# A change to a kernel

A Trainium2 kernel in raw Bass. Each change is traced through the code before it is run; then its result is given, and at the end why.

## The inputs

From the reference program:

~~~python
kernel_name = 'mk_xattn_ffn_d1_seqx_r8_3459d7'
~~~

The reference program's inputs, by name, type and shape:

~~~text
x: float32 [4, 256, 256]
ctx_512: float32 [4, 64, 64]
L0_xattn_Wq: float32 [2048, 256]
L0_xattn_w_kc_q: float32 [16, 128, 192]
L0_xattn_w_kc_kv: float32 [16, 128, 64]
L0_xattn_W_qr: float32 [16, 192, 64]
L0_xattn_W_kr: float32 [16, 64, 64]
L0_xattn_Wo: float32 [256, 2048]
L0_ffn_router_weight: float32 [64, 256]
L0_ffn_e_bias: float32 [64]
L0_ffn_w_gate: float32 [64, 256, 88]
L0_ffn_w_up: float32 [64, 256, 88]
L0_ffn_w_down: float32 [64, 88, 256]
L0_ffn_sh_gate: float32 [256, 88]
L0_ffn_sh_up: float32 [256, 88]
L0_ffn_sh_down: float32 [88, 256]
~~~

## The kernel

This version passes the check below.

~~~python
import concourse.bass as bass
from concourse import mybir
from contextlib import ExitStack
P = 128
BATCH, SEQ, DIM = 4, 256, 256
TOK = BATCH * SEQ
TILES = TOK // P
TPB = SEQ // P
KEYS, DC = 64, 64
HEADS, HK, DQ, RK = 16, 128, 192, 64
PAIRS = HEADS // 2
QC = 2
QP = DQ // QC
CH = DIM // P
EXP, GRP, EPG = 64, 8, 8
TOPG, TOPK, FF = 4, 8, 88
CAP = 128
SCALE = 2.5
EPS = 1e-5
OUTS = 4
WARM = 3
NSUM = 4
TABLE = [m % 4 if m < 48 else m % 3 if m < 60 else m % 2 for m in range(EXP)]
CLOSING = (3, 2, 0, 1)
BIG = 3.0e38
PICKED = 2048.0
FAR = CAP - PICKED
NOROW = 2.0 * EXP * CAP
ROW = DIM + EXP + 4
C_NUM = DIM + EXP
C_IDENT = 0
C_KEY = C_IDENT + P
C_TOK = C_KEY + EXP
C_COS = C_TOK + TILES
C_SIN = C_COS + DC
C_TRI = C_SIN + DC
C_ALL = C_TRI + P
def program(nc, a, out, dbg):
    f32, f16, u32 = mybir.dt.float32, mybir.dt.float16, mybir.dt.uint32
    ALU, ACT, AX = mybir.AluOpType, mybir.ActivationFunctionType, mybir.AxisListType
    ctx = ExitStack()
    with ctx:
        def sb(name, shape, dt=f32):
            return ctx.enter_context(nc.sbuf_tensor(name, shape, dt))
        def sem(name):
            return ctx.enter_context(nc.semaphore(name))
        xe_table = nc.dram_tensor("xe_table", (EXP * CAP, ROW), f32, kind="Internal").ap()
        sums = [nc.dram_tensor(f"sums{s}", (TOK + CAP, DIM), f32, kind="Internal").ap() for s in range(NSUM)]
        const = sb("const", [P, C_ALL])
        x = sb("x", [P, TILES, DIM])
        hn = sb("hn", [P, TILES, ROW])
        hnT = sb("hnT", [P, CH, TOK])
        bd = sb("bd", [P, BATCH, 2, KEYS])
        g_sb = sb("g_sb", [P, CH, BATCH, PAIRS, P])
        v_sb = sb("v_sb", [P, BATCH, PAIRS, DIM])
        region = sb("region", [P, 26624])
        small = sb("small", [P, 2048])
        near16 = sb("near16", [P, P], f16)
        ones16 = sb("ones16", [P, P], f16)
        def view(base, off, *dims):
            n = 1
            for d in dims:
                n *= d
            ap = base[:, off:off + n]
            if len(dims) == 2:
                ap = ap.rearrange("p (a b) -> p a b", b=dims[1])
            if len(dims) == 3:
                ap = ap.rearrange("p (a b c) -> p a b c", b=dims[1], c=dims[2])
            if len(dims) == 4:
                ap = ap.rearrange("p (a b c d) -> p a b c d", b=dims[1], c=dims[2], d=dims[3])
            return ap
        wkcq = view(region, 0, HEADS, QC, HK)
        wqr = view(region, 4096, HEADS, QC, RK)
        wkr = view(region, 6144, PAIRS, 2, DC)
        a_sb = view(region, 8192, PAIRS, HK)
        e_sb = view(region, 10240, HEADS, DC)
        wkv = view(region, 11264, HEADS, DC)
        wq = view(region, 12288, HEADS, DIM)
        wo = view(region, 16384, HEADS, DIM)
        c_sb = view(region, 20480, PAIRS, DIM)
        f_sb = view(region, 22528, PAIRS, DIM)
        ctx_sb = view(region, 24576, 2, DC)
        kvr = view(region, 24704, 2, 2 * DC)
        kvt = view(region, 24960, 2, DC)
        p_sb = view(region, 4864, 2, HEADS * KEYS)
        pt_sb = view(region, 6912, 2, PAIRS, P)
        WG = EPG * CH * 2 * FF
        WD = EPG * DIM
        WSLOTS = 4
        w_at = [12288, 12288 + WG + WD, 0, WG + WD]
        wgu_sb = [view(region, o, EPG, CH, 2 * FF) for o in w_at]
        wdn_sb = [view(region, o + WG, EPG, DIM) for o in w_at]
        h_sh = view(region, 22016, TOK)
        empty = view(region, 26240 - ROW, ROW)
        zeros = view(region, 26240, DIM)
        g_flat = g_sb[:, :, :, :, :].rearrange("p a b c d -> p (a b c d)")
        v_flat = v_sb[:, :, :, :].rearrange("p a b c -> p (a b c)")
        XS = 3
        xe = [view(g_flat, s * GRP * ROW, GRP, ROW) for s in range(XS)]
        xt = [view(v_flat, s * 512, 2, CH, CAP) for s in range(2)]
        sg = [view(v_flat, 1024 + s * 256, 2, FF) for s in range(2)]
        hw = [view(v_flat, 1536 + s * 256, 2, FF) for s in range(2)]
        ht = [view(v_flat, 2048 + s * 256, 2, CAP) for s in range(2)]
        YS = 4
        ysb = [view(v_flat, 2560 + s * 512, 2, DIM) for s in range(YS)]
        sg_sh = view(v_flat, 4608, 512)
        SLOT = GRP * ROW
        acc = [view(g_flat, 2 * SLOT, TILES, DIM), view(g_flat, SLOT, TILES, DIM), view(g_flat, 0, TILES, DIM),
               view(v_flat, 5120, TILES, DIM)]
        at = [0]
        def take(*dims):
            n = 1
            for d in dims:
                n *= d
            v = view(small, at[0], *dims)
            at[0] += n
            return v
        rmax, rsum = take(2, HEADS), take(2, HEADS)
        stats, mv = take(TILES, 6), take(TILES, 2)
        veps, lnv, rs0, rs1, rstd = take(TILES), take(TILES), take(TILES), take(TILES), take(TILES)
        ebias = take(EXP)
        el, sc = take(EXP), take(EXP)
        s0 = take(EXP + 1)
        pair = take(GRP, EPG * (EPG - 1) // 2)
        gsum = take(2 * GRP)
        top4 = take(2 * 8)
        msk = take(EXP)
        rep = take(EXP + 1)
        top8, key8 = take(8), take(TOPK)
        wsum = take(TILES)
        key, keys = take(EXP), take(EXP)
        shw = view(region, 25536, 2 * CH, FF)
        shd = view(region, 24064, DIM)
        rw = view(region, 25216, CH, EXP)
        pick16 = region[:, 24320:24576].bitcast(f16).rearrange("p (t e) -> p t e", e=EXP)
        assert at[0] <= 2048
        rows8 = sb("rows8", [P, TILES * TOPK], u32)
        ident = const[:, C_IDENT:C_IDENT + P]
        bank = [ctx.enter_context(nc.psum_tensor(f"bank{i}", [P, 512], f32)) for i in range(8)]
        names = ("ld_const ld_x ld_ctx ld_wqr0 ld_wqr1 ld_wkr ld_wkcq0 ld_wkcq1 ld_wq0 ld_wq1 ld_wkv ld_wo ld_router ld_sh ld_empty "
                 "wkr_zero filled zeroed ctx_roped bd_zero zero_ok num_ok prep_mm prep_act prep_dve stats1 rstd1 hn1 "
                 "scores nmax expd probs pt pt_sb attn x_ok stats2 rstd2 hn2 "
                 "hn2T hn2T_sb logits elog pick slot_read rows weights spread "
                 "sh_gu sh_act sh_h sh_dn sh_added "
                 "tx xt_ok gu silu h th ht_ok dn y_ok "
                 "added outd d_chain a_chain small_ok").split()
        S = {n: sem(n) for n in names}
        s_w = [sem(f"ld_expert{s}") for s in range(WSLOTS)]
        s_xe = [[sem(f"ld_rows{s}_{pr}") for pr in range(4)] for s in range(XS)]
        s_sum = [sem(f"summed{s}") for s in range(NSUM)]
        s_acc = [[sem(f"ld_sums{s}_{q}") for q in range(OUTS)] for s in range(NSUM)]
        def sums_after(m, s):
            return 16 * TABLE[:max(m, 0)].count(s)
        block = ctx.enter_context(nc.Block())
        TPV = 2 * PAIRS
        items = ([("A", n) for n in range(2)] + [("K", 0)] + [("E", n) for n in range(2)]
                 + [("C", n) for n in range(4)] + [("G", n) for n in range(12)]
                 + [("H", n) for n in range(4)] + [("G", n) for n in range(12, 16)]
                 + [("F", n) for n in range(4)] + [("V", n) for n in range(TPV)])
        NI = len(items)
        NV = NI - 4 - TPV
        bank_of = [n % 8 if n < NV else 4 + (n - NV) % 4 for n in range(NI)]
        by_act = [n < 13 or n % 2 == 0 for n, it in enumerate(items[:NV])]
        by_act += [j % 3 == 0 for j in range(4 + TPV)]
        def out_by(n):
            a = sum(by_act[:n + 1])
            return a, n + 1 - a
        def move_out(eng, kind, j, n, copy, done):
            b = bank[bank_of[n]]
            if kind == "K":
                eng.wait_ge(S["bd_zero"], 1)
                src = b[:, 0:256].rearrange("p (b k) -> p b k", b=BATCH)
                copy(bd[0:DC, :, 0, :], src[0:DC])
                copy(bd[DC:P, :, 1, :], src[DC:P]).then_inc(done, 1)
            if kind == "A":
                copy(a_sb[:, 4 * j:4 * j + 4, :], b[:, :].rearrange("p (a k) -> p a k", a=4)).then_inc(done, 1)
            if kind == "E":
                copy(e_sb[:, 8 * j:8 * j + 8, :], b[:, :].rearrange("p (h d) -> p h d", d=DC)).then_inc(done, 1)
            if kind == "C":
                copy(c_sb[:, 2 * j:2 * j + 2, :], b[:, :].rearrange("p (a m) -> p a m", a=2)).then_inc(done, 1)
            if kind == "F":
                copy(f_sb[:, 2 * j:2 * j + 2, :], b[:, :].rearrange("p (a m) -> p a m", a=2)).then_inc(done, 1)
            if kind == "H":
                copy(hnT[:, :, 2 * j * P:(2 * j + 2) * P],
                     b[:, :].rearrange("p (c m) -> p c m", c=CH)).then_inc(done, 1)
            if kind == "G":
                copy(g_sb[:, j % 2, :, j // 2, :], b[:, :].rearrange("p (b k) -> p b k", b=BATCH)).then_inc(done, 1)
            if kind == "V":
                copy(v_sb[:, 2 * (j % 2):2 * (j % 2) + 2, j // 2, :],
                     b[:, :].rearrange("p (b m) -> p b m", b=2)).then_inc(done, 1)
        @block.sync
        def _(sp):
            for j in range(2):
                hs = slice(8 * j, 8 * j + 8)
                sp.dma_start(wqr[0:QP, hs, :, :], a["wqr"][:, hs, :, :]).then_inc(S[f"ld_wqr{j}"], 16)
                sp.dma_start(wkcq[0:QP, hs, :, :], a["wkcq"][:, hs, :, :]).then_inc(S[f"ld_wkcq{j}"], 16)
                if j == 0:
                    sp.dma_start(ctx_sb[:, :, :], a["ctx"]).then_inc(S["ld_ctx"], 16)
                    sp.dma_start(const[:, :], a["const"]).then_inc(S["ld_const"], 16)
            sp.wait_ge(S["wkr_zero"], 1)
            for h2 in range(2):
                hs = slice(h2 * RK, (h2 + 1) * RK)
                sp.dma_start(wkr[hs, :, h2, :], a["wkr"][hs]).then_inc(S["ld_wkr"], 16)
            for j in range(2):
                hs = slice(8 * j, 8 * j + 8)
                sp.dma_start(wq[:, hs, :], a["wq"][:, hs, :]).then_inc(S[f"ld_wq{j}"], 16)
            sp.dma_start(x[:, :, :], a["x"].rearrange("(t p) m -> p t m", p=P)).then_inc(S["ld_x"], 16)
            sp.dma_start(wkv[:, :, :], a["wkv"]).then_inc(S["ld_wkv"], 16)
            sp.dma_start(wo[:, :, :], a["wo"]).then_inc(S["ld_wo"], 16)
            sp.dma_start(rw[:, :, :], a["rw"]).then_inc(S["ld_router"], 16)
            sp.dma_start(ebias, a["ebias"]).then_inc(S["ld_router"], 16)
            sp.dma_start(shw[:, :, :], a["shw"]).then_inc(S["ld_sh"], 16)
            sp.dma_start(empty, a["empty"]).then_inc(S["ld_empty"], 16)
            sp.wait_ge(S["ld_empty"], 16)
            for i in range(EPG):
                sp.dma_start(xe_table[i * GRP * CAP:(i + 1) * GRP * CAP, :].rearrange("(s g) m -> s g m", g=GRP),
                             empty.unsqueeze(1).to_broadcast([P, GRP, ROW])).then_inc(S["filled"], 16)
            sp.wait_ge(S["zero_ok"], 1)
            for s in range(NSUM):
                sp.dma_start(sums[s].rearrange("(t p) m -> p t m", p=P),
                             zeros.unsqueeze(1).to_broadcast([P, TILES + 1, DIM])).then_inc(S["zeroed"], 16)
            def load_weights(n):
                i, pr = n // 4, n % 4
                s, gs = i % WSLOTS, slice(2 * pr, 2 * pr + 2)
                sp.dma_start(wgu_sb[s][:, gs], a["wgu"][i, :, gs]).then_inc(s_w[s], 16)
                sp.dma_start(wdn_sb[s][0:FF, gs], a["wdn"][i, :, gs]).then_inc(s_w[s], 16)
            def load_rows(n):
                i, pr = n // 4, n % 4
                gs = slice(2 * pr, 2 * pr + 2)
                src = xe_table[i * GRP * CAP:(i + 1) * GRP * CAP, :].rearrange("(s g) m -> s g m", g=GRP)
                sp.dma_start(xe[i % XS][:, gs, :], src[:, gs, :]).then_inc(s_xe[i % XS][pr], 16)
            sp.wait_ge(S["prep_mm"], NI)
            sp.dma_start(shd[0:FF, :], a["shd"]).then_inc(S["ld_sh"], 16)
            for n in range(3 * 4):
                load_weights(n)
            sp.wait_ge(S["attn"], TILES)
            for n in range(3 * 4, 4 * 4):
                load_weights(n)
            sp.wait_ge(S["spread"], 16 * TILES * TOPK)
            for n in range(4 * XS):
                load_rows(n)
            LAG = 3
            for n in range(EXP // 2):
                if n + 4 * WSLOTS < EXP // 2:
                    sp.wait_ge(S["dn"], n + 1)
                    load_weights(n + 4 * WSLOTS)
                m = n - LAG
                if m >= 0 and m + 4 * XS < EXP // 2:
                    for s in range(NSUM):
                        sp.wait_ge(s_sum[s], sums_after(2 * m + 2, s))
                    load_rows(m + 4 * XS)
            for s in CLOSING:
                for r in range(NSUM) if s != CLOSING[0] else ():
                    sp.wait_ge(s_sum[r], sums_after(EXP - EPG, r))
                sp.wait_ge(s_sum[s], sums_after(EXP, s))
                for q in range(OUTS):
                    ts = slice(q * TILES // OUTS, (q + 1) * TILES // OUTS)
                    sp.dma_start(acc[s][:, ts, :],
                                 sums[s][0:TOK, :].rearrange("(t p) m -> p t m", p=P)[:, ts, :]).then_inc(s_acc[s][q], 16)
            for q in range(OUTS):
                ts = slice(q * TILES // OUTS, (q + 1) * TILES // OUTS)
                sp.wait_ge(S["added"], (NSUM - 1) * OUTS + q + 1)
                sp.dma_start(out.rearrange("(t p) m -> p t m", p=P)[:, ts, :], x[:, ts, :]).then_inc(S["outd"], 16)
            sp.wait_ge(S["outd"], 16 * OUTS)
        @block.tensor
        def _(pe):
            mm, tr = nc.tensor.matmul, nc.tensor.transpose
            def settle(n):
                act, dve = out_by(n)
                pe.wait_ge(S["prep_act"], act)
                if dve:
                    pe.wait_ge(S["prep_dve"], dve)
            def scores(t):
                if t >= 2:
                    pe.wait_ge(S["expd"], t - 1)
                for half in range(2):
                    if t == 0:
                        settle(NV - 5 if half == 0 else NV - 1)
                    for c in range(CH):
                        last = mm(bank[2 * (t % 2) + half][:, :], hnT[:, c, t * P:(t + 1) * P],
                                  g_sb[:, c, t // TPB, 4 * half:4 * half + 4, :].rearrange("p a b -> p (a b)"),
                                  start=(c == 0), stop=(c == CH - 1))
                last.then_inc(S["scores"], 1)
            pe.wait_ge(S["bd_zero"], 1)
            for w in range(WARM):
                mm(bank[0][:, :], bd[:, 0].rearrange("p h k -> p (h k)"), bd[:, :, :, :].rearrange("p b h k -> p (b h k)"),
                   start=True, stop=True)
            seen = set()
            for n, (kind, j) in enumerate(items):
                b = bank[bank_of[n]]
                if n == NV:
                    scores(0)
                if n == NV + 8:
                    scores(1)
                if n >= 8:
                    settle(n - 8 if n < NV else max(n - 4, NV - 1))
                first = kind not in seen
                seen.add(kind)
                if kind == "K":
                    pe.wait_ge(S["ctx_roped"], 1)
                    pe.wait_ge(S["ld_const"], 16)
                    for c in range(2):
                        last = tr(b[:, c * P:(c + 1) * P], kvr[:, c, :], ident)
                if kind == "A":
                    pe.wait_ge(S[f"ld_wqr{j}"], 16)
                    pe.wait_ge(S[f"ld_wkcq{j}"], 16)
                    for q in range(4):
                        for c in range(QC):
                            for h2 in range(2):
                                h = 8 * j + 2 * q + h2
                                last = mm(b[h2 * RK:(h2 + 1) * RK, q * HK:(q + 1) * HK], wqr[0:QP, h, c, :],
                                          wkcq[0:QP, h, c, :], start=(c == 0), stop=(c == QC - 1))
                if kind == "E":
                    if first:
                        pe.wait_ge(S["ld_wkr"], 32)
                    settle(items.index(("A", j)))
                    for q in range(4):
                        p = 4 * j + q
                        last = mm(b[:, q * P:(q + 1) * P], a_sb[:, p, :], wkr[:, p, :, :].rearrange("p a d -> p (a d)"),
                                  start=True, stop=True)
                if kind == "C":
                    settle(items.index(("E", j // 2)))
                    pe.wait_ge(S[f"ld_wq{j // 2}"], 16)
                    for q in range(2):
                        for h2 in range(2):
                            h = 4 * j + 2 * q + h2
                            last = mm(b[h2 * DC:(h2 + 1) * DC, q * DIM:(q + 1) * DIM], e_sb[:, h, :], wq[:, h, :],
                                      start=True, stop=True)
                if kind == "F":
                    if first:
                        pe.wait_ge(S["ld_wkv"], 16)
                        pe.wait_ge(S["ld_wo"], 16)
                    for q in range(2):
                        for h2 in range(2):
                            h = 4 * j + 2 * q + h2
                            last = mm(b[h2 * DC:(h2 + 1) * DC, q * DIM:(q + 1) * DIM], wkv[:, h, :], wo[:, h, :],
                                      start=True, stop=True)
                if kind == "H":
                    pe.wait_ge(S["hn1"], 2 * j + 2)
                    for q in range(2):
                        for c in range(CH):
                            o = (c * 2 + q) * P
                            last = tr(b[:, o:o + P], hn[:, 2 * j + q, c * P:(c + 1) * P], ident)
                if kind == "G":
                    p, c = j // 2, j % 2
                    settle(items.index(("C", p // 2)))
                    last = mm(b[:, :], c_sb[:, p, c * P:(c + 1) * P],
                              bd[:, :, :, :].rearrange("p b h k -> p (b h k)"), start=True, stop=True)
                if kind == "V":
                    p, bp = j // 2, j % 2
                    for q in range(2):
                        last = mm(b[:, q * DIM:(q + 1) * DIM],
                                  bd[:, 2 * bp + q, :, :].rearrange("p h k -> p (h k)"),
                                  f_sb[:, p, :], start=True, stop=True)
                last.then_inc(S["prep_mm"], 1)
            def turn_probs(t):
                pe.wait_ge(S["probs"], t + 1)
                if t:
                    pe.wait_ge(S["pt_sb"], 2 * t)
                for half in range(2):
                    if t == 0:
                        settle(NI - 4 + half)
                    for q in range(4):
                        p = 4 * half + q
                        last = tr(bank[4 + half][:, q * P:(q + 1) * P], p_sb[:, t % 2, p * P:(p + 1) * P], ident)
                    last.then_inc(S["pt"], 1)
            def attend(t, half):
                if half == 0 and t:
                    pe.wait_ge(S["x_ok"], t)
                if half == 0 and t >= 3:
                    pe.wait_ge(S["slot_read"], t - 2)
                if t == 0:
                    settle(NI - 1)
                pe.wait_ge(S["pt_sb"], 2 * t + 1 + half)
                for p in range(4 * half, 4 * half + 4):
                    last = mm(bank[6][:, 0:DIM], pt_sb[:, t % 2, p, :], v_sb[:, t // TPB, p, :],
                              start=(p == 0), stop=(p == PAIRS - 1))
                return last
            turned, routed = [0], [0]
            def bank7_read():
                if turned[0]:
                    pe.wait_ge(S["hn2T_sb"], turned[0])
                if routed[0]:
                    pe.wait_ge(S["elog"], routed[0])
            def turn_hn2(t):
                pe.wait_ge(S["hn2"], t + 1)
                bank7_read()
                for c in range(CH):
                    last = tr(bank[7][:, c * P:(c + 1) * P], hn[:, t, c * P:(c + 1) * P], ident)
                last.then_inc(S["hn2T"], 1)
                turned[0] = t + 1
            def route_logits(t):
                bank7_read()
                if t == 0:
                    pe.wait_ge(S["ld_router"], 32)
                for c in range(CH):
                    last = mm(bank[7][:, 256:256 + EXP], hnT[:, c, t * P:(t + 1) * P], rw[:, c, :],
                              start=(c == 0), stop=(c == CH - 1))
                last.then_inc(S["logits"], 1)
                routed[0] = t + 1
            def slot_numbers(t):
                pe.wait_ge(S["pick"], t + 1)
                if t >= TILES - 2:
                    pe.wait_ge(S["slot_read"], t)
                    pe.wait_ge(S["x_ok"], TILES)
                o = bank[6][:, 256:256 + EXP]
                last = mm(o, near16[:, :], pick16[:, t, :], start=True, stop=(t == 0))
                for q in range(t):
                    last = mm(o, ones16[:, :], pick16[:, q, :], start=False, stop=(q == t - 1))
                return last
            def shared_gate_up(half):
                if half == 0:
                    pe.wait_ge(S["ld_sh"], 32)
                    pe.wait_ge(S["expd"], TILES)
                pe.wait_ge(S["hn2T_sb"], 4 * half + 4)
                for gu in range(2):
                    for c in range(CH):
                        last = mm(bank[2 * half + gu][0:FF, :], shw[:, gu * CH + c, :],
                                  hnT[:, c, half * 512:(half + 1) * 512], start=(c == 0), stop=(c == CH - 1))
                last.then_inc(S["sh_gu"], 1)
            for t in range(TILES + 2):
                if t < TILES:
                    turn_probs(t)
                if t + 2 < TILES:
                    scores(t + 2)
                if t < TILES:
                    last = attend(t, 0)
                if t >= TILES:
                    shared_gate_up(t - TILES)
                if 1 <= t <= TILES:
                    turn_hn2(t - 1)
                if t < TILES:
                    last = attend(t, 1)
                if t == TILES:
                    route_logits(t - 1)
                if t >= 2:
                    last = slot_numbers(t - 2)
                last.then_inc(S["attn"], 1)
                if 1 <= t < TILES:
                    route_logits(t - 1)
            for t in range(TILES):
                if t % 4 == 0:
                    pe.wait_ge(S["sh_h"], t // 4 + 1)
                if t == 0:
                    pe.wait_ge(S["pt_sb"], 2 * TILES)
                b = bank[(4, 5, 2, 3)[t // 2]]
                last = mm(b[:, (t % 2) * DIM:(t % 2 + 1) * DIM], h_sh[0:FF, t * P:(t + 1) * P], shd[0:FF, :],
                          start=True, stop=True)
                if t % 2:
                    last.then_inc(S["sh_dn"], 1)
            def turn_rows(n):
                i, pr = n // 4, n % 4
                pe.wait_ge(s_xe[i % XS][pr], 16 * (i // XS + 1))
                if n >= 2:
                    pe.wait_ge(S["xt_ok"], n - 1)
                for q in range(2):
                    for c in range(CH):
                        last = tr(bank[n % 2][:, (q * CH + c) * P:(q * CH + c + 1) * P],
                                  xe[i % XS][:, 2 * pr + q, c * P:(c + 1) * P], ident)
                last.then_inc(S["tx"], 1)
            def gate_up(n):
                i, pr = n // 4, n % 4
                if pr == 0:
                    pe.wait_ge(s_w[i % WSLOTS], 16 * EPG * (i // WSLOTS + 1))
                pe.wait_ge(S["xt_ok"], n + 1)
                if n >= 2:
                    pe.wait_ge(S["h"], n - 1)
                for q in range(2):
                    for c in range(CH):
                        last = mm(bank[2 + n % 2][:, q * 2 * FF:(q + 1) * 2 * FF], xt[n % 2][:, q, c, :],
                                  wgu_sb[i % WSLOTS][:, 2 * pr + q, c, :], start=(c == 0), stop=(c == CH - 1))
                last.then_inc(S["gu"], 1)
            def turn_hidden(n):
                pe.wait_ge(S["h"], n + 1)
                if n >= 2:
                    pe.wait_ge(S["ht_ok"], n - 1)
                for q in range(2):
                    last = tr(bank[4 + n % 2][0:FF, q * CAP:(q + 1) * CAP], hw[n % 2][:, q, :], ident)
                last.then_inc(S["th"], 1)
            def down(n):
                i, pr = n // 4, n % 4
                pe.wait_ge(S["ht_ok"], n + 1)
                if n >= 2:
                    pe.wait_ge(S["y_ok"], n - 1)
                for q in range(2):
                    last = mm(bank[6 + n % 2][:, q * DIM:(q + 1) * DIM], ht[n % 2][0:FF, q, :],
                              wdn_sb[i % WSLOTS][0:FF, 2 * pr + q, :], start=True, stop=True)
                last.then_inc(S["dn"], 1)
            pe.wait_ge(S["sh_added"], TILES // 2)
            pe.wait_ge(S["slot_read"], TILES)
            NP = EXP // 2
            for n in range(NP + 3):
                if n < NP:
                    turn_rows(n)
                if 2 <= n < NP + 2:
                    turn_hidden(n - 2)
                if 1 <= n < NP + 1:
                    gate_up(n - 1)
                if n >= 3:
                    down(n - 3)
        @block.scalar
        def _(act):
            A = nc.scalar.activation
            nc.scalar.preload_act_table_set("natural_log_exp_and_others")
            def copy_out(o, i):
                return A(o, i, ACT.Copy)
            def rsqrt_seed(ts, ready, n, done):
                act.wait_ge(ready, n)
                A(lnv[:, ts], veps[:, ts], ACT.Ln, scale=-2.0).then_inc(S["a_chain"], 1)
                act.wait_ge(S["a_chain"], n)
                A(rs0[:, ts], lnv[:, ts], ACT.Exp, scale=-0.5).then_inc(done, 1)
            def exp_scores(t, h0=0, h1=HEADS):
                if h0 == 0:
                    act.wait_ge(S["nmax"], t + 1)
                    if t >= 2:
                        act.wait_ge(S["pt"], 2 * (t - 1))
                for h in range(h0, h1):
                    last = A(p_sb[:, t % 2, h * KEYS:(h + 1) * KEYS],
                             bank[2 * (t % 2) + h // 8][:, h % 8 * KEYS:(h % 8 + 1) * KEYS], ACT.Exp,
                             bias=rmax[:, t % 2, h:h + 1], accum_out=rsum[:, t % 2, h:h + 1])
                if h1 == HEADS:
                    last.then_inc(S["expd"], 1)
            for n, (kind, j) in enumerate(items):
                if n == 11:
                    rsqrt_seed(slice(0, TILES), S["stats1"], 1, S["rstd1"])
                if by_act[n]:
                    act.wait_ge(S["prep_mm"], n + 1)
                    move_out(act, kind, j, n, copy_out, S["prep_act"])
                if n >= NV and by_act[n]:
                    q = (n - NV) // 3
                    if q < 6:
                        exp_scores(q // 4, 4 * (q % 4), 4 * (q % 4) + 4)
            exp_scores(1, 8)
            for t in range(TILES + 1):
                if t < TILES:
                    for half in range(2):
                        act.wait_ge(S["pt"], 2 * t + half + 1)
                        if t >= 2:
                            act.wait_ge(S["attn"], t - 1)
                        A(pt_sb[:, t % 2, 4 * half:4 * half + 4, :],
                          bank[4 + half][:, :].rearrange("p (a b) -> p a b", b=P), ACT.Copy).then_inc(S["pt_sb"], 1)
                if t >= 1:
                    act.wait_ge(S["stats2"], t)
                    A(lnv[:, t - 1:t], veps[:, t - 1:t], ACT.Ln, scale=-2.0).then_inc(S["a_chain"], 1)
                    act.wait_ge(S["a_chain"], t + 1)
                    A(rs0[:, t - 1:t], lnv[:, t - 1:t], ACT.Exp, scale=-0.5).then_inc(S["rstd2"], 1)
                if t >= 1:
                    act.wait_ge(S["hn2T"], t)
                    act.wait_ge(S["scores"], t)
                    A(hnT[:, :, (t - 1) * P:t * P], bank[7][:, 0:DIM].rearrange("p (c q) -> p c q", c=CH),
                      ACT.Copy).then_inc(S["hn2T_sb"], 1)
                if t + 2 < TILES:
                    exp_scores(t + 2, 0, 8)
                if t >= 1:
                    act.wait_ge(S["logits"], t)
                    if t >= 2:
                        act.wait_ge(S["pick"], t - 1)
                    A(el, bank[7][:, 256:256 + EXP], ACT.Exp, scale=-1.0).then_inc(S["elog"], 1)
                if t + 2 < TILES:
                    exp_scores(t + 2, 8, 16)
            for half in range(2):
                act.wait_ge(S["sh_gu"], half + 1)
                if half:
                    act.wait_ge(S["sh_h"], half)
                A(sg_sh[0:FF, :], bank[2 * half][0:FF, :], ACT.Silu).then_inc(S["sh_act"], 1)
            def rows_out(n):
                act.wait_ge(S["tx"], n + 1)
                if n >= 2:
                    act.wait_ge(S["gu"], n - 1)
                A(xt[n % 2], bank[n % 2][:, :].rearrange("p (q c s) -> p q c s", q=2, c=CH),
                  ACT.Copy).then_inc(S["xt_ok"], 1)
            def hidden_out(n):
                act.wait_ge(S["th"], n + 1)
                if n >= 2:
                    act.wait_ge(S["dn"], n - 1)
                A(ht[n % 2][0:FF], bank[4 + n % 2][0:FF, 0:2 * CAP].rearrange("p (q s) -> p q s", q=2),
                  ACT.Copy).then_inc(S["ht_ok"], 1)
            def silu(n):
                act.wait_ge(S["gu"], n + 1)
                if n >= 2:
                    act.wait_ge(S["h"], n - 1)
                A(sg[n % 2], bank[2 + n % 2][:, 0:4 * FF].rearrange("p (q u f) -> p q u f", q=2, u=2)[:, :, 0, :],
                  ACT.Silu).then_inc(S["silu"], 1)
            NP = EXP // 2
            for n in range(NP + 2):
                if n < NP:
                    rows_out(n)
                if n >= 2:
                    hidden_out(n - 2)
                if 1 <= n < NP + 1:
                    silu(n - 1)
        @block.vector
        def _(dve):
            V = nc.vector
            n_chain = [0]
            def then(ins):
                n_chain[0] += 1
                ins.then_inc(S["d_chain"], 1)
                dve.wait_ge(S["d_chain"], n_chain[0])
            def mark(ins):
                n_chain[0] += 1
                ins.then_inc(S["d_chain"], 1)
                return n_chain[0]
            def after(value):
                dve.wait_ge(S["d_chain"], value)
            V.memset(bd[:, :, :, :], 0.0).then_inc(S["bd_zero"], 1)
            V.memset(wkr, 0.0).then_inc(S["wkr_zero"], 1)
            V.memset(zeros, 0.0).then_inc(S["zero_ok"], 1)
            V.memset(ones16[:, :], 1.0)
            V.memset(hn[:, :, C_NUM:ROW], 0.0)
            V.memset(top4, BIG)
            V.memset(s0[:, EXP:EXP + 1], 1e-20)
            V.memset(rep[:, EXP:EXP + 1], -BIG)
            then(V.memset(gsum, BIG))
            dve.wait_ge(S["ld_ctx"], 16)
            dve.wait_ge(S["ld_const"], 16)
            V.tensor_copy(near16[:, :], const[:, C_TRI:C_TRI + P])
            V.tensor_copy(hn[:, :, C_NUM].bitcast(u32), const[:, C_TOK:C_TOK + TILES])
            cosv, sinv = const[:, C_COS:C_COS + DC], const[:, C_SIN:C_SIN + DC]
            hd = DC // 2
            for c in range(2):
                V.tensor_tensor(kvt[:, c, 0:hd], ctx_sb[:, c, hd:DC], sinv[:, 0:hd], ALU.mult)
                V.tensor_tensor(kvt[:, c, hd:DC], ctx_sb[:, c, 0:hd], sinv[:, hd:DC], ALU.mult)
                then(V.tensor_tensor(kvr[:, c, 0:DC], ctx_sb[:, c, :], cosv, ALU.mult))
                then(V.tensor_tensor(kvr[:, c, 0:DC], kvr[:, c, 0:DC], kvt[:, c, :], ALU.add))
                last = V.tensor_copy(kvr[:, c, DC:2 * DC], kvr[:, c, 0:DC])
            last.then_inc(S["ctx_roped"], 1)
            def ln_stats(t):
                then(V.bn_stats(stats[:, t, :], x[:, t, :]))
                return V.bn_aggr(mv[:, t, :], stats[:, t, :])
            def refine(ts):
                then(V.tensor_tensor(rs1[:, ts], rs0[:, ts], veps[:, ts], ALU.mult))
                then(V.tensor_tensor(rs1[:, ts], rs1[:, ts], rs0[:, ts], ALU.mult))
                then(V.scalar_tensor_tensor(rstd[:, ts], rs1[:, ts], 1.5, rs0[:, ts], ALU.add, ALU.mult))
            dve.wait_ge(S["ld_x"], 16)
            for t in range(TILES):
                last = ln_stats(t)
            then(last)
            V.tensor_scalar(veps, mv[:, :, 1], EPS, -0.5, ALU.add, ALU.mult).then_inc(S["stats1"], 1)
            dve.wait_ge(S["rstd1"], 1)
            refine(slice(0, TILES))
            for t in range(TILES):
                V.tensor_scalar(hn[:, t, 0:DIM], x[:, t, :], mv[:, t, 0:1], rstd[:, t:t + 1],
                                ALU.subtract, ALU.mult).then_inc(S["hn1"], 1)
            def softmax_max(t, half):
                if half == 0:
                    dve.wait_ge(S["scores"], t + 1)
                    if t >= 2:
                        dve.wait_ge(S["expd"], t - 1)
                last = V.tensor_reduce(rmax[:, t % 2, 8 * half:8 * half + 8],
                                       bank[2 * (t % 2) + half][:, :].rearrange("p (h k) -> p h k", h=8),
                                       AX.X, ALU.max, negate=True)
                if half == 1:
                    last.then_inc(S["nmax"], 1)
            heads = p_sb.rearrange("p b (h k) -> p b h k", h=HEADS)
            for n, (kind, j) in enumerate(items):
                if not by_act[n]:
                    dve.wait_ge(S["prep_mm"], n + 1)
                    move_out(dve, kind, j, n, V.tensor_copy, S["prep_dve"])
                if n == NV:
                    softmax_max(0, 0)
                    softmax_max(0, 1)
                if n == NV + 13:
                    dve.wait_ge(S["expd"], 1)
                    then(V.reciprocal(rsum[:, 0, :], rsum[:, 0, :]))
                    V.tensor_tensor(heads[:, 0], heads[:, 0],
                                    rsum[:, 0, :].unsqueeze(2).to_broadcast([P, HEADS, KEYS]),
                                    ALU.mult).then_inc(S["probs"], 1)
                if n == NV + 8:
                    softmax_max(1, 0)
                    softmax_max(1, 1)
            for t in range(TILES + 3):
                at1 = t - 1 if 1 <= t <= TILES else None
                pk = t - 2 if 2 <= t < TILES + 2 else None
                pl = t - 3 if t >= 3 else None
                nm = t + 1 if t + 1 < TILES else None
                mx = t + 2 if t + 2 < TILES else None
                if t:
                    dve.wait_ge(S["attn"], t)
                if pl is not None:
                    num = bank[6][:, 256:256 + EXP]
                    q = mark(V.scalar_tensor_tensor(key, num, -float(GRP), const[:, C_KEY:C_KEY + EXP],
                                                    ALU.mult, ALU.add))
                if at1 is not None:
                    V.tensor_tensor(x[:, at1, :], x[:, at1, :], bank[6][:, 0:DIM], ALU.add).then_inc(S["x_ok"], 1)
                if pl is not None:
                    after(q)
                    V.scalar_tensor_tensor(keys, num, FAR, key, ALU.is_lt, ALU.mult).then_inc(S["slot_read"], 1)
                if at1 is not None:
                    dve.wait_ge(S["x_ok"], at1 + 1)
                    a1 = mark(V.bn_stats(stats[:, at1, :], x[:, at1, :]))
                if pl is not None:
                    dve.wait_ge(S["slot_read"], pl + 1)
                    q = mark(V.max(key8, keys))
                if at1 is not None:
                    after(a1)
                    a1 = mark(V.bn_aggr(mv[:, at1, :], stats[:, at1, :]))
                if pl is not None:
                    after(q)
                    V.tensor_scalar(rows8[:, pl * TOPK:(pl + 1) * TOPK], key8, -1.0, NOROW, ALU.mult, ALU.add
                                    ).then_inc(S["rows"], 1)
                if at1 is not None:
                    after(a1)
                    V.tensor_scalar(veps[:, at1:at1 + 1], mv[:, at1, 1:2], EPS, -0.5, ALU.add, ALU.mult
                                    ).then_inc(S["stats2"], 1)
                if pk is not None:
                    dve.wait_ge(S["elog"], pk + 1)
                    p = mark(V.tensor_scalar_add(s0[:, 0:EXP], el, 1.0))
                if pk is not None:
                    after(p)
                    p = mark(V.reciprocal(s0[:, 0:EXP], s0[:, 0:EXP]))
                if pk is not None:
                    after(p)
                    p = mark(V.tensor_tensor(sc, s0[:, 0:EXP], ebias, ALU.add))
                if pk is not None:
                    after(p)
                    g = sc.rearrange("p (g e) -> p g e", g=GRP)
                    o = 0
                    for d in range(1, EPG):
                        last = V.tensor_tensor(pair[:, :, o:o + EPG - d], g[:, :, 0:EPG - d], g[:, :, d:EPG], ALU.add)
                        o += EPG - d
                    p = mark(last)
                if nm is not None:
                    dve.wait_ge(S["expd"], nm + 1)
                    n = mark(V.reciprocal(rsum[:, nm % 2, :], rsum[:, nm % 2, :]))
                if pk is not None:
                    after(p)
                    p = mark(V.tensor_reduce(gsum[:, 0:GRP], pair, AX.X, ALU.max))
                if nm is not None:
                    after(n)
                    V.tensor_tensor(heads[:, nm % 2], heads[:, nm % 2],
                                    rsum[:, nm % 2, :].unsqueeze(2).to_broadcast([P, HEADS, KEYS]),
                                    ALU.mult).then_inc(S["probs"], 1)
                if at1 is not None:
                    dve.wait_ge(S["rstd2"], at1 + 1)
                    ts = slice(at1, at1 + 1)
                    a1 = mark(V.scalar_tensor_tensor(rs1[:, ts], rs0[:, ts], veps[:, ts], rs0[:, ts],
                                                     ALU.mult, ALU.mult))
                if pk is not None:
                    after(p)
                    p = mark(V.max(top4[:, 0:8], gsum[:, 0:GRP]))
                if at1 is not None:
                    after(a1)
                    a1 = mark(V.scalar_tensor_tensor(rstd[:, ts], rs1[:, ts], 1.5, rs0[:, ts], ALU.add, ALU.mult))
                if pk is not None:
                    after(p)
                    p = mark(V.match_replace(rep[:, 0:2 * GRP], top4.rearrange("p (a b) -> p a b", b=8)[:, :, 0:TOPG],
                                             gsum, -BIG))
                if at1 is not None:
                    after(a1)
                    V.tensor_scalar(hn[:, at1, 0:DIM], x[:, at1, :], mv[:, at1, 0:1], rstd[:, at1:at1 + 1],
                                    ALU.subtract, ALU.mult).then_inc(S["hn2"], 1)
                if pk is not None:
                    after(p)
                    p = mark(V.scalar_tensor_tensor(msk.rearrange("p (g e) -> p g e", g=GRP),
                                                    rep[:, 0:GRP].unsqueeze(2).to_broadcast([P, GRP, EPG]), -BIG, g,
                                                    ALU.is_equal, ALU.mult))
                if mx is not None:
                    softmax_max(mx, 0)
                if pk is not None:
                    after(p)
                    p = mark(V.max(top8, msk))
                if mx is not None:
                    softmax_max(mx, 1)
                if pk is not None:
                    after(p)
                    p = mark(V.match_replace(rep[:, 0:EXP], top8, msk, -BIG))
                if pk is not None:
                    after(p)
                    V.tensor_single_scalar(pick16[:, pk, :], rep[:, 0:EXP], -BIG, ALU.is_equal).then_inc(S["pick"], 1)
                    then(V.scalar_tensor_tensor(s0, rep, -BIG, s0, ALU.is_equal, ALU.mult,
                                                accum_out=wsum[:, pk:pk + 1]))
                    then(V.reciprocal(wsum[:, pk:pk + 1], wsum[:, pk:pk + 1]))
                    V.tensor_scalar(hn[:, pk, DIM:DIM + EXP], s0[:, 0:EXP], wsum[:, pk:pk + 1], SCALE,
                                    ALU.mult, ALU.mult).then_inc(S["weights"], 1)
            for half in range(2):
                dve.wait_ge(S["sh_act"], half + 1)
                V.tensor_tensor(h_sh[0:FF, half * 512:(half + 1) * 512], sg_sh[0:FF, :], bank[2 * half + 1][0:FF, :],
                                ALU.mult).then_inc(S["sh_h"], 1)
            for j in range(TILES // 2):
                dve.wait_ge(S["sh_dn"], j + 1)
                b = bank[(4, 5, 2, 3)[j]]
                V.tensor_tensor(x[:, 2 * j:2 * j + 2, :], x[:, 2 * j:2 * j + 2, :],
                                b[:, :].rearrange("p (t m) -> p t m", t=2), ALU.add).then_inc(S["sh_added"], 1)
            def hidden(n):
                i, pr = n // 4, n % 4
                dve.wait_ge(S["silu"], n + 1)
                if n >= 2:
                    dve.wait_ge(S["th"], n - 1)
                for q in range(2):
                    g = 2 * pr + q
                    last = V.scalar_tensor_tensor(
                        hw[n % 2][:, q, :], sg[n % 2][:, q, :],
                        xe[i % XS][:, g, DIM + GRP * g + i:DIM + GRP * g + i + 1],
                        bank[2 + n % 2][:, (2 * q + 1) * FF:(2 * q + 2) * FF], ALU.mult, ALU.mult)
                last.then_inc(S["h"], 1)
            def y_out(n):
                dve.wait_ge(S["dn"], n + 1)
                for s in range(NSUM):
                    if sums_after(2 * (n - YS + 1), s) > 0:
                        dve.wait_ge(s_sum[s], sums_after(2 * (n - YS + 1), s))
                V.tensor_copy(ysb[n % YS], bank[6 + n % 2][:, :].rearrange("p (q m) -> p q m", q=2)
                              ).then_inc(S["y_ok"], 1)
            def add_sums(k, q):
                s, ts = CLOSING[k], slice(q * TILES // OUTS, (q + 1) * TILES // OUTS)
                dve.wait_ge(s_acc[s][q], 16)
                if k:
                    dve.wait_ge(S["added"], (k - 1) * OUTS + q + 1)
                V.tensor_tensor(x[:, ts, :], x[:, ts, :], acc[s][:, ts, :], ALU.add).then_inc(S["added"], 1)
            NP = EXP // 2
            for n in range(1, NP + 3):
                if n < NP + 1:
                    hidden(n - 1)
                if n >= 3:
                    y_out(n - 3)
                q = n - (NP + 3 - OUTS)
                if q >= 0:
                    add_sums(0, q)
            for k in range(1, NSUM):
                for q in range(OUTS):
                    add_sums(k, q)
        @block.gpsimd
        def _(pool):
            G = nc.gpsimd
            pool.wait_ge(S["filled"], 16 * EPG)
            for t in range(TILES):
                pool.wait_ge(S["rows"], t + 1)
                pool.wait_ge(S["weights"], t + 1)
                for m in range(t * TOPK, (t + 1) * TOPK):
                    G.indirect_dma_start(
                        out=xe_table[:, :], out_offset=bass.IndirectOffsetOnAxis(ap=rows8[:, m:m + 1], axis=0),
                        in_=hn[:, t, :], in_offset=None,
                        bounds_check=EXP * CAP - 1, oob_is_err=False).then_inc(S["spread"], 16)
            pool.wait_ge(S["zeroed"], 16 * NSUM)
            for n in range(EXP // 2):
                i, pr = n // 4, n % 4
                pool.wait_ge(S["y_ok"], n + 1)
                for q in range(2):
                    m = 2 * n + q
                    s = TABLE[m]
                    if sums_after(m, s):
                        pool.wait_ge(s_sum[s], sums_after(m, s))
                    G.indirect_dma_start(
                        out=sums[s][:, :],
                        out_offset=bass.IndirectOffsetOnAxis(
                            ap=xe[i % XS][:, 2 * pr + q, C_NUM:C_NUM + 1].bitcast(u32), axis=0),
                        in_=ysb[n % YS][:, q, :], in_offset=None, compute_op=ALU.add).then_inc(s_sum[s], 16)
def constants():
    import numpy as np
    c = np.zeros((P, C_ALL), np.float32)
    c[:, C_IDENT:C_IDENT + P] = np.eye(P)
    e = np.arange(EXP)
    c[:, C_KEY:C_KEY + EXP] = NOROW - ((e % EPG) * GRP * CAP + e // EPG) - GRP * PICKED
    c[:, C_TOK:C_TOK + TILES] = np.arange(P)[:, None] + P * np.arange(TILES)
    inv = (1.0 / np.float32(10000.0) ** (np.arange(0, DC, 2, dtype=np.float32) / np.float32(DC))).astype(np.float32)
    fr = np.arange(KEYS, dtype=np.float32)[:, None] * inv[None, :]
    cos, sin = np.repeat(np.cos(fr), 2, -1), np.repeat(np.sin(fr), 2, -1)
    sin[:, :DC // 2] *= -1.0
    c[:, C_COS:C_COS + DC] = np.tile(cos, (P // KEYS, 1))
    c[:, C_SIN:C_SIN + DC] = np.tile(sin, (P // KEYS, 1))
    c[:, C_TRI:C_TRI + P] = np.triu(np.ones((P, P)), 1) - PICKED * np.eye(P)
    return c
def empty_row():
    import numpy as np
    r = np.zeros((P, ROW), np.float32)
    r[:, C_NUM] = (TOK + np.arange(P)).astype(np.uint32).view(np.float32)
    return r
def kernel(**inputs):
    import numpy as np
    import concourse.bacc as bacc
    from concourse.bass_utils import run_bass_kernel_spmd
    v = {k.removeprefix("L0_"): np.asarray(a) for k, a in inputs.items()}
    def pack(w):
        e, r, c = w.shape
        return w.reshape(GRP, EPG, r // P, P, c).transpose(1, 3, 0, 2, 4)
    gate, up = pack(v["ffn_w_gate"]), pack(v["ffn_w_up"])
    d = {
        "x": v["x"].reshape(TOK, DIM),
        "ctx": v["ctx_512"].reshape(2, P, DC).transpose(1, 0, 2),
        "const": constants(),
        "empty": empty_row(),
        "wq": v["xattn_Wq"].reshape(HEADS, HK, DIM).transpose(1, 0, 2),
        "wkcq": v["xattn_w_kc_q"].reshape(HEADS, HK, QC, QP).transpose(3, 0, 2, 1),
        "wqr": v["xattn_W_qr"].reshape(HEADS, QC, QP, RK).transpose(2, 0, 1, 3),
        "wkr": v["xattn_W_kr"].reshape(PAIRS, 2, DC, RK).transpose(1, 3, 0, 2).reshape(2 * RK, PAIRS, DC),
        "wkv": v["xattn_w_kc_kv"].transpose(1, 0, 2),
        "wo": v["xattn_Wo"].reshape(DIM, HEADS, HK).transpose(2, 1, 0),
        "rw": v["ffn_router_weight"].reshape(EXP, CH, P).transpose(2, 1, 0),
        "ebias": np.tile(v["ffn_e_bias"].reshape(1, EXP), (P, 1)),
        "shw": np.concatenate([v[n].reshape(CH, P, FF).transpose(1, 0, 2) for n in ("ffn_sh_gate", "ffn_sh_up")], 1),
        "shd": v["ffn_sh_down"],
        "wgu": np.concatenate([gate, up], 4).reshape(EPG, P, GRP, CH, 2 * FF),
        "wdn": v["ffn_w_down"].reshape(GRP, EPG, FF, DIM).transpose(1, 2, 0, 3),
    }
    nc = bacc.Bacc("TRN2", target_bir_lowering=False, num_devices=1)
    arrays, aps = {}, {}
    for name, arr in d.items():
        arr = np.ascontiguousarray(arr)
        arrays[f"in_{name}"] = arr
        aps[name] = nc.dram_tensor(f"in_{name}", arr.shape, mybir.dt.float32, kind="ExternalInput").ap()
    out = nc.dram_tensor("out", (TOK, DIM), mybir.dt.float32, kind="ExternalOutput").ap()
    program(nc, aps, out, None)
    r = run_bass_kernel_spmd(nc, [arrays], core_ids=[0])
    return r.results[0]["out"].reshape(BATCH, SEQ, DIM)
~~~

## The check

Each version is built for the chip and then run in the instruction-level simulator with its race detector on. The run must end, and the outputs must be finite and agree with the reference within bounds. A version can fail by a data race, a semaphore race, a deadlock, NaN or inf, wrong values, a read of memory that it has not written, or a refusal by the build. The simulator fills memory that was never written with NaN and refuses most reads of bytes that still belong to an earlier tile.

## Change 1, to the kernel above

~~~diff
--- before.py
+++ after.py
@@ -281,10 +281,12 @@
                                   g_sb[:, c, t // TPB, 4 * half:4 * half + 4, :].rearrange("p a b -> p (a b)"),
                                   start=(c == 0), stop=(c == CH - 1))
                 last.then_inc(S["scores"], 1)
+            def warm(count):
+                for w in range(count):
+                    mm(bank[0][:, :], bd[:, 0].rearrange("p h k -> p (h k)"),
+                       bd[:, :, :, :].rearrange("p b h k -> p (b h k)"), start=True, stop=True)
             pe.wait_ge(S["bd_zero"], 1)
-            for w in range(WARM):
-                mm(bank[0][:, :], bd[:, 0].rearrange("p h k -> p (h k)"), bd[:, :, :, :].rearrange("p b h k -> p (b h k)"),
-                   start=True, stop=True)
+            warm(WARM)
             seen = set()
             for n, (kind, j) in enumerate(items):
                 b = bank[bank_of[n]]
@@ -488,6 +490,8 @@
                 last.then_inc(S["dn"], 1)
             pe.wait_ge(S["sh_added"], TILES // 2)
             pe.wait_ge(S["slot_read"], TILES)
+            pe.wait_ge(S["spread"], 16 * (TILES * TOPK - 8))
+            warm(8)
             NP = EXP // 2
             for n in range(NP + 3):
                 if n < NP:
~~~

### Trace

1. Hunk by hunk.
 - Hunk 1 moves the `WARM` loop into `warm(count)`: bank 0, operand `bd`, then `warm(WARM)` in the old place.
 - Hunk 2, after the `sh_added` and `slot_read` waits, adds `pe.wait_ge(S["spread"], 16 * (TILES * TOPK - 8))` and `warm(8)`: semaphore `spread`, bank 0, `bd`.

2. Hunk 1: is the opening behaviour altered? `warm(3)` runs directly after `bd_zero` >= 1, with the same operands and the same bank. No increment is attached to these matmuls before or after the change. The instruction stream there is identical.

3. Operands of the new `warm(8)`. `bd[:, 0]` flattens to [128, 2*64] = [128, 128], and the whole of `bd` to [128, 512]. The output `bank[0][:, :]` is [128, 512] fp32, exactly one 2 KiB bank. These are legal, being the same shapes as at the start.

4. Is `bd` written and still intact at that point? The memset covers all of it, and item K writes the two diagonal halves. PE already read those through the G and V items behind `settle`, whose counts cover K. `bd` is its own tensor; the later reuse views lie in `g_flat`, `v_flat` and `region`. No later write reaches `bd`. This read is ordered.

5. Can bank 0 still be in use by another engine? Its last earlier writer is `shared_gate_up(0)`, using banks 0 and 1. ACT reads bank 0 in the first `ACT.Silu` and increments `sh_act`. DVE waits `sh_act` >= 1, multiplies and increments `sh_h`; PE waits for that before the shared down matmuls. By `sh_added` >= 4 both halves are past. The softmax reads of bank 0 precede them through `expd` >= 8. No PSUM conflict.

6. Following use of bank 0: `turn_rows(0)` writes it from PE itself, and the Trainium skill's PSUM page says PSUM writes land in issue order. The transposes overwrite all 512 columns, with `start` groups of the warm matmuls already closed. ACT reads only after `tx` >= 1. Stale warm sums do not reach `xt`.

7. Deadlock? Pool's scatters need `filled`, `rows` t+1 and `weights` t+1. The last `rows` and `weights` come from DVE trips t=10 and t=9, fed by PE's `attn` increments, all issued before the new wait. All 64 scatters can therefore issue and `spread` reaches 1024 without anything PE does later. The wait ends.

8. What exactly does the wait count? 16 * (8*8 - 8) = 896, out of 64 * 16 = 1024. Pool issues per tile eight `G.indirect_dma_start(...).then_inc(S["spread"], 16)`. For t=0, m runs 0..7, ideally reaching 128; for t=3, 24..31, ideally 512; for t=7, 56..63, ideally 1024. Is 896 the moment at which scatters 0..55 are done?

9. Between scatters Pool waits only on `rows` and `weights`, which DVE produces. Nothing on Pool or DVE waits on `spread`. So when `rows` and `weights` reach 8, scatters 56..63 may issue while members of 0..55 are still in flight. The Trainium skill's DMA page says DMAs through one engine are not ordered in completion, and that with two in flight on one semaphore an intermediate threshold can be filled by a later DMA's early engine increments. For example, scatter 55 may have posted 10 of its 16 while scatter 56 has posted 6: the sum is 896. The threshold can be met by different sets of increments.

10. Does the harm depend on data? The warm matmuls read nothing that the scatters write, and real rows are guarded by SP's `wait_ge(S["spread"], 16 * TILES * TOPK)`, then by `s_xe`. So values stay right and no data race follows. The wait itself, however, has an undetermined set of increments behind it, which is a semaphore race by definition.

11. Compare the other DMA waits. `filled` is awaited at 128 of 128, `zeroed` at 64 of 64, and `spread` on SP at 1024 of 1024. `s_w` is awaited at 128 per generation, with the next generation issued only after `dn`, which PE signals past that wait. `s_sum` increments are chained by Pool's own `sums_after(m, s)` waits. `s_xe` and `s_acc` have separate semaphores per pair or quarter. Each of those is met by one determined set; 896 of 1024 is the only mid-stream threshold over unchained DMAs.

12. Weighing: bank 0, `bd`, shapes and liveness all close, and no wrong value can follow. The remaining fault is the partial `spread` wait, present on every schedule as a wait that unordered increments can satisfy. A pass is possible only if the detector takes one Pool queue's DMAs as completing in order. The forecast is a semaphore race.

Verdict before the run: it fails with a semaphore race (chance of passing: 22 in 100).

### Result

The version failed with a semaphore race.

~~~text
SemaphoreRace: PE (I-938) waits for semaphore $147 spread >= 896, which can be met by Pool (I-3176) (incremented it to 16), Pool (I-3179) (incremented it to 32), Pool (I-3182) (incremented it to 48), Pool (I-3185) (incremented it to 64), Pool (I-3188) (incremented it to 80), Pool (I-3191) (incremented it to 96), Pool (I-3194) (incremented it to 112), Pool (I-3197) (incremented it to 128), Pool (I-3202) (incremented it to 144), Pool (I-3205) (incremented it to 160), Pool (I-3208) (incremented it to 176), Pool (I-3211) (incremented it to 192), Pool (I-3214) (incremented it to 208), Pool (I-3217) (incremented it to 224), Pool (I-3220) (incremented it to 240), Pool (I-3223) (incremented it to 256), Pool (I-3228) (incremented it to 272), Pool (I-3231) (incremented it to 288), Pool (I-3234) (incremented it to 304), Pool (I-3237) (incremented it to 320), Pool (I-3240) (incremented it to 336), P
~~~

## Trying a fix

Steps 8 and 9 found this: PE (I-938) waits for `spread` >= 896, while Pool's 64 unchained scatters raise it to 1024. The message lists them from 16 to 336 and is then cut. A repair must count all 64; SP's `spread` wait already does.

~~~diff
--- before.py
+++ after.py
@@ -491,5 +491,5 @@
             pe.wait_ge(S["sh_added"], TILES // 2)
             pe.wait_ge(S["slot_read"], TILES)
-            pe.wait_ge(S["spread"], 16 * (TILES * TOPK - 8))
+            pe.wait_ge(S["spread"], 16 * TILES * TOPK)
             warm(8)
             NP = EXP // 2
~~~

At 1024 every increment of `spread` is counted, so none is left over to fill the threshold in another's place. The eight warm matmuls stay before `turn_rows(0)`. Pool's scatters need nothing that PE issues after this wait, so it ends. Bank 0 and `bd` were ordered by the earlier waits. The remaining risk is a second fault on bank 0 that this message hid, which steps 4 to 6 make unlikely. Chance of passing: 95 in 100.

The patched version passed the check.

The run confirms that a wait for all 64 scatters has one fixed set of increments behind it; the patched version was not run on a chip. The patch cures the fault and keeps both `warm` calls. It gives up the overlap of `warm(8)` with the last eight scatters: the matmuls now start only after the count that SP awaits before `load_rows`. The check asked for no other change. Counting all 64 is one repair and not the only one, as the try's "must" suggests: a Pool wait for `spread` >= 896 before scatter 56 would order the last eight increments after the counted ones.

## Why change 1 failed

An increment that a wait did not count is safe if it is ordered after the wait, or after the increments that the wait counted. The increments of scatters 56 to 63 were ordered after neither. Before the change PE had no wait on `spread`; its row reads stood behind `s_xe` and so behind SP's full wait.

A chip's values would not suffer: `warm(8)` reads only `bd`, and row loads stay behind SP's full wait.

The trace in hindsight. The forecast was right, and by the real cause. Steps 8 and 9 decided it, and they hold. The result settles the doubt left in step 12: the detector does not take the scatters of one Pool queue as completing in order. The patched version passed with that one count raised to the total, so the operands and bank 0 in steps 3 to 6 hid no second fault that the check reports.

To carry over. When a change adds a wait on a semaphore below its total, check that each increment the wait does not count is ordered after the wait, or after the increments that it counts. If one is ordered after neither and can fill the threshold in another's place, the threshold has no fixed set of increments, even when the wait only sets timing.
